# A change to a kernel

A Trainium2 kernel in raw Bass. Each change is traced through the code before it is run; then its result is given, and at the end why.

## The inputs

From the reference program:

~~~python
kernel_name = 'mk_cond_seq_d1_seqx_r8_391b67'
~~~

The reference program's inputs, by name, type and shape:

~~~text
x: float32 [128, 32, 128]
cond_1024: float32 [128, 128]
L0_cond_W_ada: float32 [128, 768]
L0_cond_b_ada: float32 [768]
L0_cond_Wq: float32 [128, 128]
L0_cond_bq: float32 [128]
L0_cond_Wk: float32 [128, 128]
L0_cond_bk: float32 [128]
L0_cond_Wv: float32 [128, 128]
L0_cond_bv: float32 [128]
L0_cond_Wo: float32 [128, 128]
L0_cond_bo: float32 [128]
L0_cond_W1: float32 [128, 512]
L0_cond_b1: float32 [512]
L0_cond_W2: float32 [512, 128]
L0_cond_b2: float32 [128]
~~~

## The kernel

This version passes the check below. Parts that the changes do not touch are left out, as marked.

~~~python
from contextlib import ExitStack
import concourse.bass as bass
from concourse import mybir
F32 = mybir.dt.float32
ALU = mybir.AluOpType
ACT = mybir.ActivationFunctionType
AX = mybir.AxisListType
class Step:
    def __init__(self, pair, parity):
        self.pair, self.parity = pair, parity
        self.t = pair * 2 + parity
    def plus(self, d):
        parity = (self.parity + d) % 2
        return Step(self.pair + (self.parity + d - parity) // 2, parity)
def dit_block(nc, x, cond, W_ada, b_ada, Wq, bq, Wk, bk, Wv, bv, Wo, bo, W1, b1, W2, b2, out):
    B, N, D = x.shape
    P = 128
    HD = 8
    H = D // HD
    Q4 = 4
    HQ = H // Q4
    FF = W1.shape[1]
    FC = FF // P
    GROUPS = B // Q4
    SB = 4
    T = SB * P
    NS = GROUPS // SB
    BS = SB * Q4
# ... lines 29 to 35 stand in the diff
        def sb(name, shape):
            return ctx.enter_context(nc.sbuf_tensor(name, shape, F32))
        def pb(name):
            return ctx.enter_context(nc.psum_tensor(name, [P, T], F32))
        def sem(name):
            return ctx.enter_context(nc.semaphore(name))
        x_sb = sb("x_sb", [P, NS * T])
        wada_sb = sb("wada_sb", [P, 6 * D])
        cond_sb = sb("cond_sb", [B, D])
        condT = sb("condT", [D, B])
# ... lines 46 to 54 stand in the diff
        bn = sb("bn", [P, GROUPS, 6])
        mean = [sb(f"mean{i}", [P, GROUPS]) for i in (1, 2)]
        rstd = [sb(f"rstd{i}", [P, GROUPS]) for i in (1, 2)]
        ln_dif, ln_m2, ln_sq, ln_var = (sb(n, [P, GROUPS]) for n in ("ln_dif", "ln_m2", "ln_sq", "ln_var"))
# ... lines 59 to 65 stand in the diff
        vexp = [sb(f"vexp{i}", [P, BS, Q4, HQ, VW]) for i in range(2)]
        smax = [sb(f"smax{i}", [P, H]) for i in range(2)]
        sdif = [sb(f"sdif{i}", [P, H * N]) for i in range(2)]
        prob = [sb(f"prob{i}", [P, H * N]) for i in range(2)]
        probT = [sb(f"probT{i}", [P, H * N]) for i in range(2)]
        rsum = [sb(f"rsum{i}", [P, H]) for i in range(2)]
        attn = [sb(f"attn{i}", [P, SB, D]) for i in range(2)]
        attnT = sb("attnT", [P, T])
        zT = sb("zT", [D, T])
        hid = sb("hid", [P, FC, T])
        ps_s = [pb("ps_s0"), pb("ps_s1")]
# ... lines 77 to 89 stand in the diff
        (q_ps, k_ps, v_ps, q_ready, k_ready, v_ready, vx_ready, vexp_ready) = map(sem, (
            "q_ps", "k_ps", "v_ps", "q_ready", "k_ready", "v_ready", "vx_ready", "vexp_ready"))
        kexp_in = [sem(f"kexp_in{i}") for i in range(2)]
        (s_ps, max_ready, dif_ready, prob_ready, probT_ps, probT_ready, o_ps, rsum_ready, attn_ready) = map(sem, (
            "s_ps", "max_ready", "dif_ready", "prob_ready", "probT_ps", "probT_ready", "o_ps", "rsum_ready",
            "attn_ready"))
        (attnT_ps, attnT_ready, wo_ps, z_ready, zT_ps, x2_ready) = map(sem, (
            "attnT_ps", "attnT_ready", "wo_ps", "z_ready", "zT_ps", "x2_ready"))
        (ff_ps, hid_ready, w2_ps, z2_ready, z2T_ps, y_ready, y_out) = map(sem, (
            "ff_ps", "hid_ready", "w2_ps", "z2_ready", "z2T_ps", "y_ready", "y_out"))
        def tokens(t):
            return x_sb[:, bass.ds(t * T, T)]
        def ada(r, t):
            return adaT[:, r, bass.ds(t * BS, BS)].unsqueeze(2).to_broadcast([D, BS, N])
        def per_batch(ap):
            return ap.rearrange("p (b q) -> p b q", q=N)
        def per_group(stat, t):
            return stat[:, bass.ds(t * SB, SB)].unsqueeze(2).to_broadcast([P, SB, D])
        SHIFT1, SCALE1, GATE1, SHIFT2, SCALE2, GATE2 = range(6)
        block = ctx.enter_context(nc.Block())
        def both_phases_loop(eng, body):
            body(Step(0, 0), True, False)
            with eng.Fori(0, (NS - 2) // 2) as i:
                body(Step(i, 1), False, False)
                body(Step(i + 1, 0), False, False)
# ... lines 115 to 145 stand in the diff
                             tokens(t).rearrange("p (g d) -> p g d", g=SB)).then_inc(y_out, 16)
# ... lines 147 to 169 stand in the diff
                nc.gpsimd.tensor_tensor(xn3, x3, per_group(mean[ln], s.t), ALU.subtract).then_inc(xn_sub, 1)
                pool.wait_ge(xn_sub, s.t + 1 + n)
                pool.wait_ge(consts_ready, 1)
                nc.gpsimd.tensor_tensor(xn3, xn3, per_group(rstd[ln], s.t), ALU.mult).then_inc(xn_ready, 1)
            def shift(s, ln):
                n = ln * NS
                pool.wait_ge(h_scaled, s.t + 1 + n)
                pool.wait_ge(consts_ready, 1)
                h = per_batch(hT[s.parity][:, :])
                nc.gpsimd.tensor_tensor(h, h, ada(SHIFT2 if ln else SHIFT1, s.t), ALU.add).then_inc(h_ready, 1)
# ... lines 180 to 192 stand in the diff
            for p in range(2):
# ... lines 194 to 231 stand in the diff
        def _(pe):
            for done in (attnT_ps, wo_ps, zT_ps, w2_ps, z2T_ps):
# ... lines 234 to 240 stand in the diff
                last.then_inc(xnT_ps, 1)
            def project(s, w, bank, done):
                nc.tensor.matmul(bank[:, :], w[:, :], hT[s.parity][:, :], start=True, stop=True).then_inc(done, 1)
            def scores(s, j):
                for b in range(Q4):
                    q = slice(j * P + b * N, j * P + (b + 1) * N)
                    last = nc.tensor.matmul(ps_s[j % 2][b * N:(b + 1) * N, :], qT[s.parity][:, q],
                                            kexp[s.parity][:, :, q], start=True, stop=True)
                last.then_inc(s_ps, 1)
            def prob_transposes(j):
                for g in range(HQ):
                    c = slice(g * P, (g + 1) * P)
                    last = nc.tensor.transpose(ps_p[j % 2][:, c], prob[j % 2][:, c], ident[:, :])
                last.then_inc(probT_ps, 1)
            def values(s, j):
                for b in range(Q4):
                    for g in range(HQ):
                        o = g * Q4 * VW
                        last = nc.tensor.matmul(ps_o[j % 2][b * N:(b + 1) * N, o:o + Q4 * VW],
                                                probT[j % 2][:, g * P + b * N:g * P + (b + 1) * N],
# ... lines 261 to 276 stand in the diff
            project(Step(0, 0), wq_sb, ps_m[0], q_ps)
# ... lines 278 to 298 stand in the diff
                        else:
                            pe.wait_ge(x2_ready, s.t - 1 + FREE)
                        xn_transposes(s.plus(1), 0)
                    if j == 1 and not final:
                        pe.wait_ge(h_scaled, s.t + 2)
                        project(s.plus(1), wq_sb, ps_m[0], q_ps)
                    if j == 2 and not final:
                        pe.wait_ge(q_ready, s.t + 2)
# ... lines 307 to 337 stand in the diff
            def out_project(s):
                pe.wait_ge(attnT_ready, s.t + 1)
                nc.tensor.matmul(ps_m[1][:, :], wo_sb[:, :], attnT[:, :], start=True, stop=True).then_inc(wo_ps, 1)
            def branch_transposes(s, v_read):
                pe.wait_ge(v_ready, v_read)
                pe.wait_ge(z_ready, s.t + 1 + FREE)
# ... lines 344 to 390 stand in the diff
        def _(act):
            act.dma_start(wada_sb[:, :], W_ada).then_inc(w_ada_in, 16)
            act.dma_start(cond_sb[:, :], cond).then_inc(w_ada_in, 16)
            for dst, src in ((wk_sb, Wk), (wq_sb, Wq), (wv_in, Wv)):
                act.dma_start(dst[:, :], src).then_inc(w_qkv_in, 16)
            act.dma_start(wo_sb[:, :], Wo).then_inc(w_late_in, 16)
# ... lines 397 to 417 stand in the diff
                if not early:
                    act.wait_ge(o_ps, s.t * SB - SB)
                rows = slice(h4 * N, (h4 + 1) * N)
                nc.scalar.activation(vexp[s.parity][rows, :, h4, :, 0:HD],
                                     vx[rows, :].rearrange("k (b g d) -> k b g d", b=BS, g=HQ),
# ... lines 423 to 428 stand in the diff
            def take_probT(n, j, early=False):
                act.wait_ge(probT_ps, n + 1)
# ... lines 431 to 449 stand in the diff
                    if j == 1 and not final:
# ... lines 451 to 478 stand in the diff
            steps = [0]
            def ln_link(instruction):
                steps[0] += 1
                instruction.then_inc(ln_step, 1)
                dve.wait_ge(ln_step, steps[0])
            def group_stats(t, j):
                nc.vector.bn_stats(bn[:, bass.ds(t * SB + j, 1), :],
                                   x_sb[:, bass.ds(t * T + j * D, D)]).then_inc(bn_done, 1)
            def combine(ln, c0, c1):
                c = slice(c0, c1)
                me, m2e, mo, m2o = (bn[:, c, i] for i in (1, 2, 4, 5))
                nc.vector.tensor_tensor(mean[ln][:, c], me, mo, ALU.add).then_inc(ln_step, 1)
                nc.vector.tensor_tensor(ln_dif[:, c], me, mo, ALU.subtract).then_inc(ln_step, 1)
                steps[0] += 2
                ln_link(nc.vector.tensor_tensor(ln_m2[:, c], m2e, m2o, ALU.add))
                nc.vector.tensor_scalar(mean[ln][:, c], mean[ln][:, c], 0.5, None, ALU.mult).then_inc(ln_step, 1)
                nc.vector.scalar_tensor_tensor(ln_sq[:, c], ln_dif[:, c], 0.25, ln_dif[:, c], ALU.mult,
                                               ALU.mult).then_inc(ln_step, 1)
                steps[0] += 2
                ln_link(nc.vector.tensor_scalar(ln_m2[:, c], ln_m2[:, c], 1.0 / D, EPS, ALU.mult, ALU.add))
                nc.vector.tensor_tensor(ln_var[:, c], ln_m2[:, c], ln_sq[:, c], ALU.add).then_inc(ln_ready, 1)
# ... lines 500 to 515 stand in the diff
                dve.wait_ge(s_ps, n + 1)
                if not early:
                    dve.wait_ge(dif_ready, n - 1)
                nc.vector.tensor_reduce(smax[j % 2][:, :], heads, axis=AX.X, op=ALU.max).then_inc(max_ready, 1)
                dve.wait_ge(max_ready, n + 1)
                if not early:
                    dve.wait_ge(prob_ready, n - 1)
                nc.vector.tensor_tensor(sdif[j % 2][:, :].rearrange("p (h k) -> p h k", h=H), heads,
                                        smax[j % 2][:, :].unsqueeze(2).to_broadcast([P, H, N]),
                                        ALU.subtract).then_inc(dif_ready, 1)
            def normalize_heads(s, j, n, early):
                heads = ps_o[j % 2][:, 0:H * VW].rearrange("p (h w) -> p h w", w=VW)
                dve.wait_ge(o_ps, n + 1)
                if not early:
                    dve.wait_ge(attn_ready, n - 1)
                nc.vector.reciprocal(rsum[j % 2][:, :].unsqueeze(2), heads[:, :, HD:VW]).then_inc(rsum_ready, 1)
                dve.wait_ge(rsum_ready, n + 1)
                if j == 0 and not early:
                    dve.wait_ge(attnT_ps, s.t - 1 + FREE)
                nc.vector.tensor_tensor(attn[s.parity][:, j, :].rearrange("p (h d) -> p h d", d=HD),
                                        heads[:, :, 0:HD], rsum[j % 2][:, :].unsqueeze(2).to_broadcast([P, H, HD]),
                                        ALU.mult).then_inc(attn_ready, 1)
            def gate(s, r, bias, bank, ps_done, zT_read, done):
                dve.wait_ge(ps_done, s.t + 1 + FREE)
                dve.wait_ge(zT_read, s.t + FREE)
                nc.vector.scalar_tensor_tensor(per_batch(zT[:, :]), per_batch(bank[:, :]), biasT[:, bias:bias + 1],
                                               ada(r, s.t), ALU.add, ALU.mult).then_inc(done, 1)
# ... lines 543 to 621 stand in the diff
_INS = ['x', 'cond_1024', 'L0_cond_W_ada', 'L0_cond_b_ada', 'L0_cond_Wq', 'L0_cond_bq', 'L0_cond_Wk', 'L0_cond_bk',
        'L0_cond_Wv', 'L0_cond_bv', 'L0_cond_Wo', 'L0_cond_bo', 'L0_cond_W1', 'L0_cond_b1', 'L0_cond_W2',
        'L0_cond_b2']
def kernel(**inputs):
# ... lines 626 to 640 left out
~~~

## The check

Each version is built for the chip and then run in the instruction-level simulator with its race detector on. The run must end, and the outputs must be finite and agree with the reference within bounds. A version can fail by a data race, a semaphore race, a deadlock, NaN or inf, wrong values, a read of memory that it has not written, or a refusal by the build. The simulator fills memory that was never written with NaN and refuses most reads of bytes that still belong to an earlier tile.

## Change 1, to the kernel above

~~~diff
--- before.py
+++ after.py
@@ -29,7 +29,7 @@
     VW = HD + 1
     EPS = 1e-05
     SCALE = float(1.0 / (HD ** 0.5))
-    KINC = 16 * H
+    KINC = 16 * HQ
     FREE = 1
     assert N == 32 and D == P and B % (Q4 * SB) == 0 and NS % 2 == 0
     with ExitStack() as ctx:
@@ -46,9 +46,12 @@
         wq_sb, wk_sb, wv_in, wv_sb, wo_sb = (sb(n, [P, D]) for n in ("wq_sb", "wk_sb", "wv_in", "wv_sb", "wo_sb"))
         w1_sb = sb("w1_sb", [P, FF])
         w2_sb = sb("w2_sb", [P, FC * D])
-        bias_rows = sb("bias_rows", [P, P])
-        biasT = sb("biasT", [P, 15])
-        ADA_B, Q_B, K_B, O_B, F2_B, F1_B, V_B = 0, 6, 7, 8, 9, 10, 14
+        bias_rows = [sb(f"bias_rows{i}", [P, P]) for i in range(2)]
+        NB0, NB1 = 9, 2 + FC
+        biasT = sb("biasT", [P, NB0 + NB1])
+        ADA_B, Q_B, K_B, V_B, O_B, F2_B, F1_B = 0, 6, 7, 8, NB0, NB0 + 1, NB0 + 2
+        kmask = sb("kmask", [P, Q4])
+        kbias = sb("kbias", [P, Q4])
         adaT = sb("adaT", [D, 6, B])
         ident = sb("ident", [P, P])
         minus_half = sb("minus_half", [P, GROUPS])
@@ -59,7 +62,7 @@
         xn = [sb(f"xn{i}", [P, T]) for i in range(2)]
         hT = [sb(f"hT{i}", [D, T]) for i in range(2)]
         qT = [sb(f"qT{i}", [P, T]) for i in range(2)]
-        kT = [sb(f"kT{i}", [P, T]) for i in range(2)]
+        kTm = sb("kTm", [P, Q4, T])
         vT = sb("vT", [P, T])
         vx = sb("vx", [P, T])
         kexp = [sb(f"kexp{i}", [P, H, T]) for i in range(2)]
@@ -77,13 +80,14 @@
         ps_p = [pb("ps_p0"), pb("ps_p1")]
         ps_o = [pb("ps_o0"), pb("ps_o1")]
         ps_m = [pb("ps_m0"), pb("ps_m1")]
-        ps_ff = [ps_s[0], ps_s[1], ps_m[1], ps_o[1]]
+        ps_ff = [ps_s[0], ps_s[1], ps_o[1], ps_p[1]]
         x_in = [sem(f"x_in{t}") for t in range(NS)]
-        (w_ada_in, w_qkv_in, w_late_in, rows_in) = map(sem, ("w_ada_in", "w_qkv_in", "w_late_in", "rows_in"))
+        (w_ada_in, w_qkv_in, w_late_in) = map(sem, ("w_ada_in", "w_qkv_in", "w_late_in"))
+        rows_in = [sem(f"rows_in{i}") for i in range(2)]
         (rows_zero, id_zero, id_ready, consts_ready, kexp_zero, vexp_zero, vexp_ones, wv_ready) = map(sem, (
             "rows_zero", "id_zero", "id_ready", "consts_ready", "kexp_zero", "vexp_zero", "vexp_ones", "wv_ready"))
-        (setupT_ready, setupT_copied, ada_ps, ada_ready) = map(sem, (
-            "setupT_ready", "setupT_copied", "ada_ps", "ada_ready"))
+        (setupT_ready, setupT_copied, ada_ps, ada_ready, kmask_ready, kbias_ready, table_loaded) = map(sem, (
+            "setupT_ready", "setupT_copied", "ada_ps", "ada_ready", "kmask_ready", "kbias_ready", "table_loaded"))
         (bn_done, ln_step, ln_ready, rstd_ready, xn_sub, xn_ready) = map(sem, (
             "bn_done", "ln_step", "ln_ready", "rstd_ready", "xn_sub", "xn_ready"))
         (xnT_ps, h_scaled, h_ready) = map(sem, ("xnT_ps", "h_scaled", "h_ready"))
@@ -115,31 +119,39 @@
             body(Step(NS // 2 - 1, 1), False, True)
         @block.sync
         def _(sp):
-            for t in range(NS):
+            def load_x(t):
                 sp.dma_start(x_sb[:, t * T:(t + 1) * T].rearrange("p (g d) -> p g d", g=SB),
                              x[t * BS:(t + 1) * BS].rearrange("(g b) q d -> (b q) g d", g=SB)).then_inc(x_in[t], 16)
-                if t == 0:
-                    sp.wait_ge(rows_zero, 1)
-                    rows = [(b_ada, ADA_B, 6), (bq, Q_B, 1), (bk, K_B, 1), (bo, O_B, 1), (b2, F2_B, 1), (b1, F1_B, FC)]
-                    for src, r, n in rows:
-                        sp.dma_start(bias_rows[r:r + n, :], src.rearrange("(r p) -> r p", p=P)).then_inc(rows_in, 16)
-                    sp.dma_start(bias_rows[V_B:V_B + 1, :].rearrange("o (h g d) -> o h g d", h=Q4, g=HQ),
-                                 bv.rearrange("(o g h d) -> o h g d", o=1, g=HQ, h=Q4)).then_inc(rows_in, 16)
+            def load_row(i, src, r, n):
+                sp.dma_start(bias_rows[i][r:r + n, :], src.rearrange("(r p) -> r p", p=P)).then_inc(rows_in[i], 16)
+            load_x(0)
+            sp.wait_ge(rows_zero, 2)
+            load_row(0, b_ada, ADA_B, 6)
+            load_row(0, bk, K_B, 1)
+            load_row(0, bq, Q_B, 1)
+            sp.dma_start(bias_rows[0][V_B:V_B + 1, :].rearrange("o (h g d) -> o h g d", h=Q4, g=HQ),
+                         bv.rearrange("(o g h d) -> o h g d", o=1, g=HQ, h=Q4)).then_inc(rows_in[0], 16)
+            load_x(1)
+            load_x(2)
+            load_row(1, bo, 0, 1)
+            load_row(1, b2, 1, 1)
+            load_row(1, b1, 2, FC)
+            for t in range(3, NS):
+                load_x(t)
             def expand_k(s):
-                sp.wait_ge(k_ready, s.t + 1)
-                sp.wait_ge(s_ps, s.t * SB - SB)
-                for h in range(H):
-                    rows = slice(h * HD, (h + 1) * HD)
-                    sp.dma_start(kexp[s.parity][rows, h, :], kT[s.parity][rows, :]).then_inc(kexp_in[s.parity], 16)
+                sp.wait_ge(k_ready, s.t * Q4 + Q4)
+                for g in range(HQ):
+                    rows = slice(g * Q4 * HD, (g + 1) * Q4 * HD)
+                    sp.dma_start(kexp[s.parity][rows, g * Q4:(g + 1) * Q4, :],
+                                 kTm[rows, :, :]).then_inc(kexp_in[s.parity], 16)
             for t in range(2):
-                sp.wait_ge(kexp_zero, t + 2)
-                sp.wait_ge(k_ready, t + 1)
-                for h in range(H):
-                    rows = slice(h * HD, (h + 1) * HD)
-                    sp.dma_start(kexp[t][rows, h, :], kT[t][rows, :]).then_inc(kexp_in[t], 16)
+                sp.wait_ge(kexp_zero, 2 * t + 2)
+                expand_k(Step(0, t))
             with sp.Fori(1, NS // 2) as i:
-                expand_k(Step(i, 0))
-                expand_k(Step(i, 1))
+                for parity in range(2):
+                    s = Step(i, parity)
+                    sp.wait_ge(s_ps, s.t * SB - SB)
+                    expand_k(s)
             with sp.Fori(0, NS) as t:
                 sp.wait_ge(y_ready, t + 1 + FREE)
                 sp.dma_start(out[bass.ds(t * BS, BS)].rearrange("(g b) q d -> (b q) g d", g=SB),
@@ -147,23 +159,21 @@
             sp.wait_ge(y_out, 16 * NS)
         @block.gpsimd
         def _(pool):
-            pool.memset(bias_rows[:, :], 0.0).then_inc(rows_zero, 1)
+            for i in range(2):
+                pool.memset(bias_rows[i][:, :], 0.0).then_inc(rows_zero, 1)
             pool.memset(ident[:, :], 0.0).then_inc(id_zero, 1)
             pool.memset(minus_half[:, :], -0.5).then_inc(consts_ready, 1)
             pool.wait_ge(id_zero, 1)
             pool.affine_select(out=ident[:, :], in_=ident[:, :], compare_op=ALU.not_equal, fill=1.0, base=0,
                                pattern=[[-1, P]], channel_multiplier=1).then_inc(id_ready, 1)
-            pool.wait_ge(w_qkv_in, 48)
-            pool.tensor_copy(wv_sb[:, :].rearrange("p (h g d) -> p h g d", h=Q4, g=HQ),
-                             wv_in[:, :].rearrange("p (g h d) -> p h g d", h=Q4, g=HQ)).then_inc(wv_ready, 1)
-            pool.memset(kexp[0][:, H // 2:H, :], 0.0).then_inc(kexp_zero, 1)
             def rstd_of(ln, c0, c1, count):
                 pool.wait_ge(ln_ready, count)
                 pool.tensor_tensor(rstd[ln][:, c0:c1], ln_var[:, c0:c1], minus_half[:, c0:c1],
                                    ALU.pow).then_inc(rstd_ready, 1)
-            def normalize(s, ln):
+            def normalize(s, ln, unused=False):
                 n = ln * NS
-                pool.wait_ge(xnT_ps, s.t - 1 + n)
+                if not unused:
+                    pool.wait_ge(xnT_ps, s.t - 1 + n)
                 pool.wait_ge(consts_ready, 1)
                 x3 = tokens(s.t).rearrange("p (g d) -> p g d", g=SB)
                 xn3 = xn[s.parity][:, :].rearrange("p (g d) -> p g d", g=SB)
@@ -180,13 +190,15 @@
             pool.wait_ge(consts_ready, 1)
             rstd_of(0, 0, SB, 1)
             pool.wait_ge(rstd_ready, 1)
-            x3 = tokens(0).rearrange("p (g d) -> p g d", g=SB)
-            xn3 = xn[0][:, :].rearrange("p (g d) -> p g d", g=SB)
-            nc.gpsimd.tensor_tensor(xn3, x3, per_group(mean[0], 0), ALU.subtract).then_inc(xn_sub, 1)
-            pool.wait_ge(xn_sub, 1)
-            nc.gpsimd.tensor_tensor(xn3, xn3, per_group(rstd[0], 0), ALU.mult).then_inc(xn_ready, 1)
+            normalize(Step(0, 0), 0, True)
+            pool.wait_ge(w_qkv_in, 48)
+            pool.tensor_copy(wv_sb[:, :].rearrange("p (h g d) -> p h g d", h=Q4, g=HQ),
+                             wv_in[:, :].rearrange("p (g h d) -> p h g d", h=Q4, g=HQ)).then_inc(wv_ready, 1)
             shift(Step(0, 0), 0)
-            rstd_of(0, SB, GROUPS, 2)
+            pool.memset(kexp[0][:, H // 2:H, :], 0.0).then_inc(kexp_zero, 1)
+            rstd_of(0, SB, 2 * SB, 2)
+            pool.wait_ge(rstd_ready, 2)
+            normalize(Step(0, 1), 0, True)
             for p in range(2):
                 pool.memset(vexp[p][:, :, :, :, :], 0.0).then_inc(vexp_zero, 1)
             pool.wait_ge(vexp_zero, 2)
@@ -194,38 +206,33 @@
                 for h4 in range(Q4):
                     pool.memset(vexp[p][32 * h4:32 * h4 + 32, :, h4, :, HD:VW], 1.0).then_inc(vexp_ones, 1)
             pool.wait_ge(vexp_ones, 2 * Q4)
-            pool.wait_ge(rstd_ready, 2)
-            x3 = tokens(1).rearrange("p (g d) -> p g d", g=SB)
-            xn3 = xn[1][:, :].rearrange("p (g d) -> p g d", g=SB)
-            nc.gpsimd.tensor_tensor(xn3, x3, per_group(mean[0], 1), ALU.subtract).then_inc(xn_sub, 1)
-            pool.wait_ge(xn_sub, 2)
-            nc.gpsimd.tensor_tensor(xn3, xn3, per_group(rstd[0], 1), ALU.mult).then_inc(xn_ready, 1)
-            pool.memset(kexp[1][:, :, :], 0.0).then_inc(kexp_zero, 1)
+            shift(Step(0, 1), 0)
+            rstd_of(0, 2 * SB, 3 * SB, 3)
+            pool.wait_ge(rstd_ready, 3)
             normalize(Step(1, 0), 0)
-            with pool.Fori(0, (NS - 4) // 2 + 0) as i:
-                for d in (1, 2):
-                    s = Step(i, 0).plus(d)
-                    shift(s, 0)
-                    normalize(s.plus(2), 0)
-            shift(Step(NS // 2 - 2, 1), 0)
-            normalize(Step(NS // 2 - 1, 1), 0)
+            rstd_of(0, 3 * SB, GROUPS, 4)
+            pool.wait_ge(rstd_ready, 4)
+            normalize(Step(1, 1), 0)
+            with pool.Fori(1, NS // 2 - 1) as i:
+                for parity in range(2):
+                    shift(Step(i, parity), 0)
+                    normalize(Step(i + 1, parity), 0)
             shift(Step(NS // 2 - 1, 0), 0)
             shift(Step(NS // 2 - 1, 1), 0)
-            rstd_of(1, 0, (NS - 2) * SB, 3)
-            pool.wait_ge(rstd_ready, 3)
+            rstd_of(1, 0, (NS - 2) * SB, 5)
+            pool.wait_ge(rstd_ready, 5)
             normalize(Step(0, 0), 1)
             normalize(Step(0, 1), 1)
             shift(Step(0, 0), 1)
-            rstd_of(1, (NS - 2) * SB, GROUPS, 4)
-            pool.wait_ge(rstd_ready, 4)
             normalize(Step(1, 0), 1)
-            with pool.Fori(0, (NS - 4) // 2) as i:
-                for d in (1, 2):
-                    s = Step(i, 0).plus(d)
-                    shift(s, 1)
-                    normalize(s.plus(2), 1)
-            shift(Step(NS // 2 - 2, 1), 1)
-            normalize(Step(NS // 2 - 1, 1), 1)
+            shift(Step(0, 1), 1)
+            rstd_of(1, (NS - 2) * SB, GROUPS, 6)
+            pool.wait_ge(rstd_ready, 6)
+            normalize(Step(1, 1), 1)
+            with pool.Fori(1, NS // 2 - 1) as i:
+                for parity in range(2):
+                    shift(Step(i, parity), 1)
+                    normalize(Step(i + 1, parity), 1)
             shift(Step(NS // 2 - 1, 0), 1)
             shift(Step(NS // 2 - 1, 1), 1)
         @block.tensor
@@ -234,7 +241,7 @@
                 pe.sem_inc(done, FREE)
             def xn_transposes(s, ln):
                 pe.wait_ge(xn_ready, s.t + 1 + ln * NS)
-                bank = ps_p[s.parity] if ln else ps_m[0]
+                bank = ps_p[0] if ln else ps_m[0]
                 for j in range(SB):
                     last = nc.tensor.transpose(bank[:, j * P:(j + 1) * P], xn[s.parity][:, j * P:(j + 1) * P],
                                                ident[:, :])
@@ -261,16 +268,22 @@
                                                 vexp[s.parity][:, j * Q4 + b, :, g, :], start=True, stop=True)
                 last.then_inc(o_ps, 1)
             pe.wait_ge(id_ready, 1)
-            pe.wait_ge(rows_in, 16 * 7)
-            nc.tensor.transpose(ps_m[0][:, 0:P], bias_rows[:, :], ident[:, :]).then_inc(setupT_ready, 1)
             pe.wait_ge(w_ada_in, 32)
             nc.tensor.transpose(ps_m[1][:, 0:P], cond_sb[:, :], ident[:, :]).then_inc(setupT_ready, 1)
-            pe.wait_ge(setupT_copied, 2)
-            for r in range(6):
-                bank, c = ps_o[r // 4], r % 4 * B
-                nc.tensor.matmul(bank[:, c:c + B], wada_sb[:, r * D:(r + 1) * D], condT[:, :],
+            pe.wait_ge(rows_in[0], 16 * 4)
+            nc.tensor.transpose(ps_p[0][:, 0:P], bias_rows[0][:, :], ident[:, :]).then_inc(setupT_ready, 1)
+            pe.wait_ge(setupT_copied, 1)
+            def condition(r, bank):
+                nc.tensor.matmul(bank[:, :B], wada_sb[:, r * D:(r + 1) * D], condT[:, :],
                                  start=True, stop=True).then_inc(ada_ps, 1)
+            condition(SCALE1, ps_o[0])
+            condition(SHIFT1, ps_o[1])
             xn_transposes(Step(0, 0), 0)
+            condition(GATE1, ps_s[0])
+            condition(SHIFT2, ps_s[1])
+            pe.wait_ge(ada_ready, 2)
+            condition(SCALE2, ps_o[0])
+            condition(GATE2, ps_o[1])
             pe.wait_ge(h_ready, 1)
             pe.wait_ge(w_qkv_in, 48)
             project(Step(0, 0), wk_sb, ps_m[1], k_ps)
@@ -278,21 +291,21 @@
             pe.wait_ge(wv_ready, 1)
             pe.wait_ge(q_ready, 1)
             project(Step(0, 0), wv_sb, ps_m[0], v_ps)
-            pe.wait_ge(kexp_in[0], KINC)
-            scores(Step(0, 0), 0)
+            pe.wait_ge(rows_in[1], 16 * 3)
+            nc.tensor.transpose(ps_p[1][:, 0:P], bias_rows[1][:, :], ident[:, :]).then_inc(setupT_ready, 1)
+            pe.wait_ge(ada_ready, 6)
+            pe.wait_ge(setupT_copied, 3)
+            pe.wait_ge(vexp_ones, 2 * Q4)
+            pe.wait_ge(w_late_in, 48)
             def attend(s, first, final):
                 for j in range(SB):
                     n = s.t * SB + j
-                    if j < SB - 1:
-                        if not (first and j == 0):
-                            pe.wait_ge(dif_ready, n)
-                        scores(s, j + 1)
-                    elif not final:
-                        nx = s.plus(1)
-                        pe.wait_ge(dif_ready, n)
-                        pe.wait_ge(q_ready, nx.t + 1)
-                        pe.wait_ge(kexp_in[nx.parity], (nx.pair + 1) * KINC)
-                        scores(nx, 0)
+                    if j == 0:
+                        pe.wait_ge(q_ready, s.t + 1)
+                        pe.wait_ge(kexp_in[s.parity], (s.pair + 1) * KINC)
+                    if not (first and j < 2):
+                        pe.wait_ge(dif_ready, n - 1)
+                    scores(s, j)
                     if j == 0 and not final:
                         if first:
                             pe.wait_ge(v_ready, 1)
@@ -307,31 +320,32 @@
                         project(s.plus(1), wv_sb, ps_m[0], v_ps)
                     if j == 3 and not first:
                         out_project(s.plus(-1))
-                    pe.wait_ge(prob_ready, n + 1)
+                    if not (first and j == 0):
+                        pe.wait_ge(prob_ready, n)
+                        if not (first and j < 3):
+                            pe.wait_ge(probT_ready, n - 2)
+                        prob_transposes((j - 1) % SB)
                     if not (first and j < 2):
+                        before = s if j > 1 else s.plus(-1)
                         pe.wait_ge(probT_ready, n - 1)
-                    prob_transposes(j)
-                    if not (first and j == 0):
-                        before = s if j else s.plus(-1)
-                        pe.wait_ge(probT_ready, n)
                         pe.wait_ge(vexp_ready, before.t * Q4 + Q4)
-                        if not (first and j < 3):
-                            pe.wait_ge(attn_ready, n - 2)
-                        values(before, (j - 1) % SB)
+                        if not (first and j < 4):
+                            pe.wait_ge(attn_ready, n - 3)
+                        values(before, (j - 2) % SB)
                     if j == 0 and not final:
                         pe.wait_ge(h_ready, s.t + 2)
                         if first:
-                            pe.wait_ge(k_ready, 1)
+                            pe.wait_ge(k_ready, Q4)
                         else:
                             pe.wait_ge(z_ready, s.t - 1 + FREE)
                         project(s.plus(1), wk_sb, ps_m[1], k_ps)
-                    if j == 1 and not first:
+                    if j == 2 and not first:
                         attn_transposes(s.plus(-1), NS if final else s.t + 2)
                     if j == 3 and not first:
                         branch_transposes(s.plus(-1), NS if final else s.t + 2)
             def attn_transposes(s, k_read):
                 pe.wait_ge(attn_ready, s.t * SB + SB)
-                pe.wait_ge(k_ready, k_read)
+                pe.wait_ge(k_ready, k_read * Q4)
                 for j in range(SB):
                     last = nc.tensor.transpose(ps_m[1][:, j * P:(j + 1) * P], attn[s.parity][:, j, :], ident[:, :])
                 last.then_inc(attnT_ps, 1)
@@ -344,47 +358,59 @@
                 for j in range(SB):
                     last = nc.tensor.transpose(ps_m[0][:, j * P:(j + 1) * P], zT[:, j * P:(j + 1) * P], ident[:, :])
                 last.then_inc(zT_ps, 1)
-            pe.wait_ge(vexp_ones, 2 * Q4)
-            pe.wait_ge(w_late_in, 48)
             both_phases_loop(pe, attend)
+            def up(s, c, first):
+                if c == 0:
+                    pe.wait_ge(h_ready, s.t + 1 + NS)
+                if not first:
+                    pe.wait_ge(hid_ready, s.t * FC - FC + c + 1)
+                nc.tensor.matmul(ps_ff[c][:, :], w1_sb[:, c * P:(c + 1) * P], hT[s.parity][:, :],
+                                 start=True, stop=True).then_inc(ff_ps, 1)
             last_s = Step(NS // 2 - 1, 1)
+            s0 = Step(0, 0)
+            pe.wait_ge(prob_ready, GROUPS)
+            pe.wait_ge(probT_ready, GROUPS - 2)
+            prob_transposes(SB - 1)
+            pe.wait_ge(probT_ready, GROUPS - 1)
+            pe.wait_ge(attn_ready, GROUPS - 3)
+            values(last_s, SB - 2)
+            xn_transposes(s0, 1)
             pe.wait_ge(probT_ready, GROUPS)
             pe.wait_ge(attn_ready, GROUPS - 2)
             values(last_s, SB - 1)
+            pe.wait_ge(dif_ready, GROUPS)
+            up(s0, 0, True)
+            up(s0, 1, True)
             attn_transposes(last_s, NS)
+            up(s0, 2, True)
             out_project(last_s)
-            xn_transposes(Step(0, 0), 1)
+            up(s0, 3, True)
+            pe.wait_ge(h_scaled, NS + 1)
+            xn_transposes(s0.plus(1), 1)
             pe.wait_ge(x2_ready, NS - 1 + FREE)
             branch_transposes(last_s, NS)
-            def up(s, first):
-                pe.wait_ge(h_ready, s.t + 1 + NS)
-                for c in range(FC):
-                    if not first:
-                        pe.wait_ge(hid_ready, s.t * FC - FC + c + 1)
-                    nc.tensor.matmul(ps_ff[c][:, :], w1_sb[:, c * P:(c + 1) * P], hT[s.parity][:, :],
-                                     start=True, stop=True).then_inc(ff_ps, 1)
             def branch2_transposes(s):
-                pe.wait_ge(z2_ready, s.t + 1)
+                pe.wait_ge(z2_ready, s.t + 1 + FREE)
                 pe.wait_ge(x2_ready, NS + FREE)
                 pe.wait_ge(y_ready, s.t + FREE)
                 for j in range(SB):
                     last = nc.tensor.transpose(ps_m[0][:, j * P:(j + 1) * P], zT[:, j * P:(j + 1) * P], ident[:, :])
                 last.then_inc(z2T_ps, 1)
             def feed(s, first, final):
-                up(s, first)
                 if not first:
+                    for c in range(FC):
+                        up(s, c, False)
                     branch2_transposes(s.plus(-1))
-                if not final:
-                    if not first:
-                        pe.wait_ge(h_scaled, s.t + NS)
-                    xn_transposes(s.plus(1), 1)
+                    if not final:
+                        pe.wait_ge(h_scaled, s.t + 1 + NS)
+                        xn_transposes(s.plus(1), 1)
                 for c in range(FC):
                     pe.wait_ge(hid_ready, s.t * FC + c + 1)
+                    if c == 0 and not first:
+                        pe.wait_ge(z2_ready, s.t + FREE)
                     last = nc.tensor.matmul(ps_o[0][:, :], w2_sb[:, c * D:(c + 1) * D], hid[:, c, :],
                                             start=(c == 0), stop=(c == FC - 1))
                 last.then_inc(w2_ps, 1)
-            pe.wait_ge(z_ready, NS + FREE)
-            pe.wait_ge(attn_ready, GROUPS)
             both_phases_loop(pe, feed)
             branch2_transposes(last_s)
         @block.scalar
@@ -397,21 +423,27 @@
             act.dma_start(w1_sb[:, :], W1).then_inc(w_late_in, 16)
             act.dma_start(w2_sb[:, :].rearrange("p (c d) -> p c d", c=FC),
                           W2.rearrange("(c p) d -> p c d", p=P)).then_inc(w_late_in, 16)
+            act.wait_ge(consts_ready, 1)
+            nc.scalar.activation(prob[0][:, 0:1], minus_half[:, 0:1], ACT.Exp).then_inc(table_loaded, 1)
             def with_bias(dst, bank, r, done):
                 nc.scalar.activation(dst, bank[:, :], ACT.Identity, bias=biasT[:, r:r + 1]).then_inc(done, 1)
             def take_k(s, early=False):
                 act.wait_ge(k_ps, s.t + 1)
                 if not early:
-                    act.wait_ge(kexp_in[s.parity], s.pair * KINC)
-                with_bias(kT[s.parity][:, :], ps_m[1], K_B, k_ready)
+                    before = s.plus(-1)
+                    act.wait_ge(kexp_in[before.parity], (before.pair + 1) * KINC)
+                for h4 in range(Q4):
+                    nc.scalar.activation(kTm[:, h4, :], ps_m[1][:, :], ACT.Identity, scale=kmask[:, h4:h4 + 1],
+                                         bias=kbias[:, h4:h4 + 1]).then_inc(k_ready, 1)
             def take_q(s, early=False):
                 act.wait_ge(q_ps, s.t + 1)
                 if not early:
                     act.wait_ge(s_ps, s.t * SB - SB)
                 with_bias(qT[s.parity][:, :], ps_m[0], Q_B, q_ready)
-            def take_v(s):
+            def take_v(s, early=False):
                 act.wait_ge(v_ps, s.t + 1)
-                act.wait_ge(vx_ready, s.t)
+                if not early:
+                    act.wait_ge(vx_ready, s.t)
                 with_bias(vT[:, :], ps_m[0], V_B, v_ready)
             def place_v(s, h4, early=False):
                 act.wait_ge(vx_ready, s.t + 1)
@@ -423,6 +455,8 @@
                                      ACT.Copy).then_inc(vexp_ready, 1)
             def exps(n, j, early=False):
                 act.wait_ge(dif_ready, n + 1)
+                if early:
+                    act.wait_ge(table_loaded, 1)
                 if not early:
                     act.wait_ge(probT_ps, n - 1)
                 nc.scalar.activation(prob[j % 2][:, :], sdif[j % 2][:, :], ACT.Exp, scale=SCALE).then_inc(prob_ready, 1)
@@ -431,19 +465,24 @@
                 if not early:
                     act.wait_ge(o_ps, n - 1)
                 nc.scalar.activation(probT[j % 2][:, :], ps_p[j % 2][:, :], ACT.Copy).then_inc(probT_ready, 1)
+            def gelu(s, c, first):
+                act.wait_ge(ff_ps, s.t * FC + c + 1)
+                if not first:
+                    act.wait_ge(w2_ps, s.t + FREE)
+                nc.scalar.activation(hid[:, c, :], ps_ff[c][:, :], ACT.Gelu,
+                                     bias=biasT[:, F1_B + c:F1_B + c + 1]).then_inc(hid_ready, 1)
             def take_attnT(t):
                 act.wait_ge(attnT_ps, t + 1 + FREE)
                 act.wait_ge(wo_ps, t + FREE)
                 nc.scalar.activation(attnT[:, :], ps_m[1][:, :], ACT.Copy).then_inc(attnT_ready, 1)
-            act.wait_ge(setupT_copied, 1)
+            act.wait_ge(kbias_ready, 1)
             s0 = Step(0, 0)
             take_k(s0, True)
             take_q(s0, True)
+            take_v(s0, True)
             act.wait_ge(vexp_zero, 2)
-            take_v(s0)
             for h4 in range(Q4):
                 place_v(s0, h4, True)
-            exps(0, 0, True)
             def attend(s, first, final):
                 for j in range(SB):
                     n = s.t * SB + j
@@ -451,28 +490,29 @@
                         take_q(s.plus(1), first)
                     if j == 2 and not final:
                         take_v(s.plus(1))
-                    take_probT(n, j, first and j < 2)
+                    if not (first and j == 0):
+                        take_probT(n - 1, (j - 1) % SB, first and j < 3)
                     if j == 3 and not final:
                         place_v(s.plus(1), 0, first)
                         place_v(s.plus(1), 1, first)
-                    if not (final and j == SB - 1):
-                        exps(n + 1, j + 1, first and j == 0)
+                    exps(n, j, first and j < 2)
                     if j == 0 and not final:
-                        take_k(s.plus(1), first)
-                    if j == 1 and not first:
+                        take_k(s.plus(1))
+                    if j == 2 and not first:
                         take_attnT(s.t - 1)
                     if j == 3 and not final:
                         place_v(s.plus(1), 2, first)
                         place_v(s.plus(1), 3, first)
             both_phases_loop(act, attend)
-            take_attnT(NS - 1)
+            take_probT(GROUPS - 1, SB - 1)
+            for c in range(FC):
+                if c == 2:
+                    take_attnT(NS - 1)
+                gelu(s0, c, True)
             def gelus(s, first, final):
-                for c in range(FC):
-                    act.wait_ge(ff_ps, s.t * FC + c + 1)
-                    if not first:
-                        act.wait_ge(w2_ps, s.t + FREE)
-                    nc.scalar.activation(hid[:, c, :], ps_ff[c][:, :], ACT.Gelu,
-                                         bias=biasT[:, F1_B + c:F1_B + c + 1]).then_inc(hid_ready, 1)
+                if not first:
+                    for c in range(FC):
+                        gelu(s, c, False)
             both_phases_loop(act, gelus)
         @block.vector
         def _(dve):
@@ -500,16 +540,17 @@
             def scale_h(s, ln, early=False):
                 n = ln * NS
                 dve.wait_ge(xnT_ps, s.t + 1 + n)
-                if ln:
+                if ln and not early:
                     dve.wait_ge(ff_ps, s.t * FC - FC)
                 elif not early:
                     dve.wait_ge(v_ps, s.t - 1)
-                bank = ps_p[s.parity] if ln else ps_m[0]
+                bank = ps_p[0] if ln else ps_m[0]
                 nc.vector.tensor_tensor(per_batch(hT[s.parity][:, :]), per_batch(bank[:, :]),
                                         ada(SCALE2 if ln else SCALE1, s.t), ALU.mult).then_inc(h_scaled, 1)
-            def v_blocks(s):
+            def v_blocks(s, early=False):
                 dve.wait_ge(v_ready, s.t + 1)
-                dve.wait_ge(vexp_ready, s.t * Q4)
+                if not early:
+                    dve.wait_ge(vexp_ready, s.t * Q4)
                 nc.vector.transpose(vx[:, :], vT[:, :]).then_inc(vx_ready, 1)
             def less_max(n, j, early=False):
                 heads = ps_s[j % 2][:, :].rearrange("p (h k) -> p h k", h=H)
@@ -543,79 +584,100 @@
             def add_branch(s, ps_done, done):
                 dve.wait_ge(ps_done, s.t + 1 + FREE)
                 nc.vector.tensor_tensor(tokens(s.t), ps_m[0][:, :], tokens(s.t), ALU.add).then_inc(done, 1)
-            for done in (x2_ready, z_ready, y_ready):
+            for done in (x2_ready, z_ready, z2_ready, y_ready):
                 dve.sem_inc(done, FREE)
-            dve.memset(kexp[0][:, 0:H // 2, :], 0.0).then_inc(kexp_zero, 1)
+            def stats_of(t):
+                for j in range(SB):
+                    group_stats(t, j)
             dve.wait_ge(x_in[0], 16)
-            for j in range(SB):
-                group_stats(0, j)
+            stats_of(0)
             dve.wait_ge(bn_done, SB)
             combine(0, 0, SB)
+            dve.wait_ge(id_ready, 1)
+            nc.vector.tensor_reduce(kmask[:, :], ident[:, :].rearrange("p (g h d) -> p h g d", g=HQ, h=Q4),
+                                    axis=AX.XY, op=ALU.add).then_inc(kmask_ready, 1)
             dve.wait_ge(setupT_ready, 1)
-            nc.vector.tensor_copy(biasT[:, :], ps_m[0][:, 0:15]).then_inc(setupT_copied, 1)
+            nc.vector.tensor_copy(condT[:, :], ps_m[1][:, 0:P]).then_inc(setupT_copied, 1)
             dve.wait_ge(setupT_ready, 2)
-            nc.vector.tensor_copy(condT[:, :], ps_m[1][:, 0:P]).then_inc(setupT_copied, 1)
+            nc.vector.tensor_copy(biasT[:, 0:NB0], ps_p[0][:, 0:NB0]).then_inc(setupT_copied, 1)
             dve.wait_ge(setupT_copied, 2)
-            for r in range(6):
-                bank, c = ps_o[r // 4], r % 4 * B
-                dve.wait_ge(ada_ps, 4 if r < 4 else 6)
-                nc.vector.tensor_scalar(adaT[:, r, :], bank[:, c:c + B], biasT[:, ADA_B + r:ADA_B + r + 1],
+            dve.wait_ge(kmask_ready, 1)
+            nc.vector.tensor_scalar(kbias[:, :], kmask[:, :], biasT[:, K_B:K_B + 1], None, ALU.mult).then_inc(
+                kbias_ready, 1)
+            def take_condition(count, r, bank):
+                dve.wait_ge(ada_ps, count)
+                nc.vector.tensor_scalar(adaT[:, r, :], bank[:, :B], biasT[:, ADA_B + r:ADA_B + r + 1],
                                         1.0 if r in (SCALE1, SCALE2) else 0.0, ALU.add, ALU.add).then_inc(ada_ready, 1)
-            dve.wait_ge(ada_ready, 6)
+            take_condition(1, SCALE1, ps_o[0])
+            take_condition(2, SHIFT1, ps_o[1])
+            dve.wait_ge(ada_ready, 2)
             scale_h(Step(0, 0), 0, True)
-            for t in range(1, NS):
-                dve.wait_ge(x_in[t], 16)
-            with dve.Fori(1, NS) as t:
-                for j in range(SB):
-                    group_stats(t, j)
-            dve.wait_ge(bn_done, GROUPS)
-            combine(0, SB, GROUPS)
-            v_blocks(Step(0, 0))
-            less_max(0, 0, True)
+            dve.memset(kexp[0][:, 0:H // 2, :], 0.0).then_inc(kexp_zero, 1)
+            dve.wait_ge(x_in[1], 16)
+            stats_of(1)
+            dve.wait_ge(bn_done, 2 * SB)
+            dve.wait_ge(rstd_ready, 1)
+            combine(0, SB, 2 * SB)
+            take_condition(3, GATE1, ps_s[0])
+            take_condition(4, SHIFT2, ps_s[1])
+            take_condition(5, SCALE2, ps_o[0])
+            take_condition(6, GATE2, ps_o[1])
+            dve.wait_ge(setupT_ready, 3)
+            nc.vector.tensor_copy(biasT[:, NB0:NB0 + NB1], ps_p[1][:, 0:NB1]).then_inc(setupT_copied, 1)
+            v_blocks(Step(0, 0), True)
+            for p in range(2):
+                dve.memset(kexp[1][:, p * H // 2:(p + 1) * H // 2, :], 0.0).then_inc(kexp_zero, 1)
             def attend(s, first, final):
                 for j in range(SB):
                     n = s.t * SB + j
-                    if not (final and j == SB - 1):
-                        less_max(n + 1, j + 1, first and j == 0)
+                    less_max(n, j, first and j < 2)
                     if j == 0 and not final:
                         scale_h(s.plus(1), 0, first)
                     if j == 3 and not first:
                         gate(s.plus(-1), GATE1, O_B, ps_m[1], wo_ps, zT_ps, z_ready)
-                    if not (first and j == 0):
-                        before = s if j else s.plus(-1)
-                        normalize_heads(before, (j - 1) % SB, n - 1, first and j < 3)
+                    if not (first and j < 2):
+                        normalize_heads(s if j > 1 else s.plus(-1), (j - 2) % SB, n - 2, first)
                     if j == 2 and not final:
                         v_blocks(s.plus(1))
                     if j == 3 and not first:
                         add_branch(s.plus(-1), zT_ps, x2_ready)
                         dve.wait_ge(x2_ready, s.t + FREE)
-                        for g in range(SB):
-                            group_stats(s.plus(-1).t, g)
+                        stats_of(s.plus(-1).t)
+                    if first:
+                        for t in ((2,), (3, 4), (5, 6), (7,))[j]:
+                            dve.wait_ge(x_in[t], 16)
+                            stats_of(t)
+                        if j == 0:
+                            dve.wait_ge(bn_done, 3 * SB)
+                            dve.wait_ge(rstd_ready, 2)
+                            combine(0, 2 * SB, 3 * SB)
+                        if j == 3:
+                            dve.wait_ge(bn_done, GROUPS)
+                            dve.wait_ge(rstd_ready, 3)
+                            combine(0, 3 * SB, GROUPS)
                     if final and j == 0:
                         dve.wait_ge(bn_done, GROUPS + (NS - 2) * SB)
-                        dve.wait_ge(rstd_ready, 2)
+                        dve.wait_ge(rstd_ready, 4)
                         combine(1, 0, (NS - 2) * SB)
             both_phases_loop(dve, attend)
             last_s = Step(NS // 2 - 1, 1)
+            normalize_heads(last_s, SB - 2, GROUPS - 2, False)
+            scale_h(Step(0, 0), 1, True)
             normalize_heads(last_s, SB - 1, GROUPS - 1, False)
             gate(last_s, GATE1, O_B, ps_m[1], wo_ps, zT_ps, z_ready)
-            scale_h2_first = Step(0, 0)
-            dve.wait_ge(xnT_ps, 1 + NS)
-            nc.vector.tensor_tensor(per_batch(hT[0][:, :]), per_batch(ps_p[0][:, :]), ada(SCALE2, 0),
-                                    ALU.mult).then_inc(h_scaled, 1)
+            scale_h(Step(0, 1), 1, True)
             add_branch(last_s, zT_ps, x2_ready)
             dve.wait_ge(x2_ready, NS + FREE)
-            for g in range(SB):
-                group_stats(last_s.t, g)
+            stats_of(last_s.t)
             dve.wait_ge(bn_done, 2 * GROUPS)
-            dve.wait_ge(rstd_ready, 3)
+            dve.wait_ge(rstd_ready, 5)
             combine(1, (NS - 2) * SB, GROUPS)
             def feed(s, first, final):
                 if not first:
                     gate(s.plus(-1), GATE2, F2_B, ps_o[0], w2_ps, z2T_ps, z2_ready)
                     add_branch(s.plus(-1), z2T_ps, y_ready)
-                if not final:
-                    scale_h(s.plus(1), 1)
+                    if not final:
+                        scale_h(s.plus(1), 1)
             both_phases_loop(dve, feed)
             gate(last_s, GATE2, F2_B, ps_o[0], w2_ps, z2T_ps, z2_ready)
             add_branch(last_s, z2T_ps, y_ready)
~~~

### Trace

1. Hunks, in order.
- KINC becomes 16*HQ = 64.
- `bias_rows` splits in two; `biasT` gets new column numbers; `kmask` and `kbias` are new.
- `kT` pair becomes one `kTm` [P, 4, T].
- `ps_ff` becomes ps_s0, ps_s1, ps_o1, ps_p1; new semaphores.
- Sync queue: loads reordered, `expand_k` uses four DMAs, `kexp_zero` thresholds become 2 and 4.
- GpSimd: later `kexp[0]` half memset; `kexp[1]` memset removed; LN1 statistics in four parts.
- PE: setup uses six banks; scores, transposes and values shift by one stage; the first `up` moves out of the loop.
- ACT: table load, masked `take_k`, `gelu` split.
- DVE: mask, `kexp[1]` memsets, statistics moved into the first trip, tail reordered.

2. Masked k. H = 16, HQ = 4, HD = 8. Reducing `ident` as "p (g h d) -> p h g d" over XY gives `kmask[p,h]` = 1 exactly when (p//8)%4 = h. `kTm[:, h4, :]` is k times mask plus `kbias` = mask times bk. For group g, rows 32g..32g+31 go to heads 4g..4g+3, so each head row block gets its own k and zeros elsewhere. Values are right. Four DMAs at 16 give 64 = KINC. `kmask` is written after `id_ready`, `kbias` after `kmask_ready` and `setupT_copied` 2, and ACT waits `kbias_ready`. Closed.

3. Is the single `kTm` overwritten too soon? `take_k(t)` waits `kexp_in[before.parity] >= (before.pair + 1) * KINC`: for t=1, kexp_in[0] >= 64; for t=2, kexp_in[1] >= 64. All DMAs of the previous step have then landed. `kexp` reuse: at t=2 SP waits s_ps >= 4, the four scores of t=0. Closed.

4. `kexp` zeroing. Increments on `kexp_zero`:
- P0: GpSimd memset of `kexp[0][:, 8:16, :]`, after `shift(Step(0, 0), 0)`.
- D0: DVE memset of `kexp[0][:, 0:8, :]`, after the first `scale_h`.
- D1, D2: DVE memsets of the halves of `kexp[1]`, after `v_blocks(Step(0, 0), True)`.

SP does `sp.wait_ge(kexp_zero, 2 * t + 2)`: 2 for t=0, 4 for t=1. The wait for 4 needs all four. The wait for 2 is meant for P0 and D0. Can D0 and D1 meet it?

5. That requires D1 before P0 finishes. DVE waits ahead of D1: x_in[0], x_in[1], bn_done, id_ready, setupT_ready up to 3, ada_ps up to 6, xnT_ps 1, rstd_ready 1, v_ready 1 in `v_blocks`, and DVE's own ln_step, kmask_ready 1, setupT_copied 2 and ada_ready 2. Tracing v_ready 1 back: ACT `take_v(s0, True)` after v_ps 1; PE's v projection after h_ready 1, w_qkv_in 48, wv_ready 1, q_ready 1. The h_ready increment belongs to `shift(Step(0, 0), 0)`, the instruction just ahead of P0 on GpSimd, and wv_ready and rstd_ready 1 are earlier still. setupT_ready 3 adds rows_in[1], which depends on rows_zero 2 only. No wait on the DVE side reaches P0. The next GpSimd event past P0 is rstd_ready 2, which DVE first waits for inside `attend`, after D1 and D2.

6. Does another wait on SP close it? `expand_k` then waits `k_ready >= 4`, from ACT; that comes from k_ps 1 and h_ready 1, again ahead of P0. So P0 is unordered with D1 and with SP's first expansion. If D1 counts in place of P0, the DMAs for g = 2 and 3 write `kexp[0]` heads 8..15 while the memset may still write them. In likely timing P0 (4096 elements per partition) may finish before the k, q and v projections with six ACT passes, so values may come out right, but nothing enforces it.

7. Was the old code ordered? There the wait was 2, with P0 and D0 unordered, and the third increment, GpSimd's `kexp[1]` memset, followed rstd_ready 2, hence `ln_ready` 2, hence a combine that DVE issued after D0. Also it followed P0 on its own engine, the latter by engine order. So the third could not substitute. The change moves that third increment to DVE and loses the link.

8. Remaining places. Setup banks: ps_o0/1 are reused after ada_ready 2, and ps_s, ps_o, ps_p after ada_ready 6 and setupT_copied 3. ps_m[1] holds the condT transpose; PE waits setupT_copied 1 before anything later writes it. Closed.

9. LN1 counts: combines give ln_ready 1, 2, 3, 4, then 5 and 6 for LN2; `rstd_of` waits those numbers. DVE waits rstd_ready 1, 2, 3, 4, 5 before later combines. First trip: j=0 combines t=2 and j=3 the rest; `normalize(Step(1, 1), 0)` needs rstd_ready 4, after j=3 of t=0, and its transposes come in t=2. No cycle.

10. Attention skew. n=0: scores only. n=1: scores, prob transpose 0. n=2: scores need dif_ready 1, values 0 need probT_ready 1. ACT does `take_probT(n - 1)` then `exps(n)`, whose guard is probT_ps >= n-1, the transpose of n-2. DVE normalizes n-2. A middle trip, n=8: scores need dif_ready 7, values of 6 need attn_ready 5; the producers are earlier in each queue. The last trip leaves transpose 31, values 30 and 31, all issued after the loop. Closed.

11. FF start: ps_ff[0..1] after dif_ready GROUPS; ps_o1 after `attn_transposes` waits attn_ready GROUPS; ps_p1 after probT_ready GROUPS. ACT order gelu 0, 1, attnT, gelu 2, 3 matches PE's up 0, 1, transposes, up 2, out_project, up 3. `z2_ready` gains FREE by DVE and its PE waits count it. Closed.

12. Forecast. No certain wrong value, deadlock or space fault shows; `kTm` adds only 4 KiB. The one open fault is the wait `kexp_zero >= 2` with D1 able to stand in for P0. It surfaces at SP's first expansion, as a wait that different increments can meet; the overlapping write of `kexp[0]` is its data consequence. A semaphore race is the likely first report, with a plain data race next.

Verdict before the run: it fails with a semaphore race (chance of passing: 25 in 100).

### Result

The version failed with a semaphore race.

~~~text
SemaphoreRace: DVE (I-1700) increments semaphore 117:kexp_zero from 2 to 3 and is not ordered after SP (I-69)'s wait for it >= 2, which can be met by Pool (I-163) (incremented it to 2) and also by this update: on hardware the wait may pass after either.
~~~

## Trying a fix

Steps 4 to 6 found this: Pool I-163 is P0, DVE I-1700 is D1, taking `kexp_zero` from 2 to 3, and SP I-69 is the wait for 2. DVE must wait for P0 and D0 ahead of D1; one wait does that.

~~~diff
--- before.py
+++ after.py
@@ -626,4 +626,5 @@
             nc.vector.tensor_copy(biasT[:, NB0:NB0 + NB1], ps_p[1][:, 0:NB1]).then_inc(setupT_copied, 1)
             v_blocks(Step(0, 0), True)
+            dve.wait_ge(kexp_zero, 2)
             for p in range(2):
                 dve.memset(kexp[1][:, p * H // 2:(p + 1) * H // 2, :], 0.0).then_inc(kexp_zero, 1)
~~~

Only P0 and D0 can meet the new wait, since D1 and D2 follow it on DVE. Both are thus ordered after the increments that SP's wait for 2 counts, and SP's wait for 4 still needs all four. P0 needs `h_scaled` 1, issued earlier by DVE, so no cycle forms. The remaining risk is a second fault, hidden so far, in the reordered attention or feed-forward stages. Chance of passing: 77 in 100.

The patched version passed the check.

The pass bears the cause out and shows no second fault behind it; the patched version was not run on a chip. The patch cures the race but adds more order than needed: the `kexp[1]` memsets now wait for a Pool memset of the other buffer, which gives up that overlap. The DVE work after them begins with `less_max`, whose scores need the expanded `kexp[0]` and so that Pool memset in any case. "DVE must wait" is too strong: one counter per buffer would also do.

## Why change 1 failed

The rule, the simulator's, is that an increment which a wait did not count, but which could meet it in place of one it counted, must be ordered after that wait or after the increments it counted. Before the change the third increment was Pool's, behind Pool's own memset and a `rstd_ready` that led back past DVE's. By the code a chip is exposed too: the four DMAs could run while Pool still zeroes heads 8 to 15. That timing was not run.

The trace in hindsight. The forecast was right. Step 5 decided it, and step 7 correctly named the old protection.

One false step is step 1, "setup uses six banks": the setup transposes and `condition` calls write seven, `ps_m[1]`, `ps_p[0]`, `ps_p[1]`, `ps_o[0]`, `ps_o[1]`, `ps_s[0]` and `ps_s[1]`, and `ps_m[0]` from `xn_transposes` makes eight. Nothing rested on that count.

The failing run settles the wait for 2. Of step 6's guess about timing, it shows only that Pool's increment came before D1's; it does not say whether Pool's memset ended before the projections, and it reports no data overlap. The patched version passed with the lines that steps 8 to 11 traced left as they were, so no second fault showed in them.

To carry over. When increments of a shared counter move to another engine, check for each lower threshold whether the moved increment can arrive before one that the wait was meant for. Here a wait for the counted increments, on the engine that took the moved ones over, is enough; one semaphore per buffer would give each wait exactly its own memsets without ordering the two buffers against each other.
